# A change to a kernel

A Trainium2 kernel in raw Bass. Each change is traced through the code before it is run; then its result is given, and at the end why.

## The inputs

From the reference program:

~~~python
kernel_name = 'mk_vit_tower_cls_d2_tok_img1024_r4_108501'
~~~

The reference program's inputs, by name, type and shape:

~~~text
x: float32 [8, 1, 512, 256]
cls_tok: float32 [1, 1, 256]
L0_tok_w_qkv: float32 [768, 256]
L0_tok_b_qkv: float32 [768]
L0_tok_w_out: float32 [256, 256]
L0_tok_b_out: float32 [256]
L0_attn_W_alpha_w: float32 [256, 256]
L0_attn_W_alpha_b: float32 [256]
L0_attn_W_B_w: float32 [256, 256]
L0_attn_W_B_b: float32 [256]
L0_attn_W_C_w: float32 [256, 256]
L0_attn_W_C_b: float32 [256]
L0_attn_D_param: float32 [256]
L0_attn_ln_w: float32 [256]
L0_attn_ln_b: float32 [256]
L0_ffn_w1: float32 [1024, 256]
L0_ffn_conv_w: float32 [1024, 1, 3]
L0_ffn_conv_b: float32 [1024]
L0_ffn_w2: float32 [256, 1024]
L1_attn_W_in: float32 [1024, 256]
L1_attn_conv_w: float32 [512, 1, 4]
L1_attn_conv_b: float32 [512]
L1_attn_A_log: float32 [512, 16]
L1_attn_W_dt: float32 [512, 64]
L1_attn_b_dt: float32 [512]
L1_attn_W_B: float32 [16, 256]
L1_attn_W_C: float32 [16, 256]
L1_attn_W_out: float32 [256, 512]
L1_ffn_w_gate: float32 [1024, 256]
L1_ffn_w_up: float32 [1024, 256]
L1_ffn_w_down: float32 [256, 1024]
~~~

## The kernel

This version passes the check below. Parts that the changes do not touch are left out, as marked.

~~~python
from contextlib import ExitStack
import numpy as np
import concourse.bass as bass
from concourse import mybir
F32 = mybir.dt.float32
BF16 = mybir.dt.bfloat16
ALU = mybir.AluOpType
ACT = mybir.ActivationFunctionType
AX_X = mybir.AxisListType.X
RADD = bass.bass_isa.ReduceOp.add
B, S, D = 8, 512, 256
T = S + 1
P = 128
KT = D // P
H, HD = 16, 16
HG = 4
NG = H // HG
QT = S // P
HID = 1024
HT = HID // P
DI, NS, DTR = 512, 16, 64
DT = DI // P
PAIR = 2
TURNS = B // PAIR
EPS = 1e-5
QMAX = 127.0
ROUND = 1.5 * 2.0 ** 23
SPLIT = T // 2 + 1
CHUNKS = ((0, P), (P, P), (SPLIT, P), (SPLIT + P, P), (2 * P, 1))
BANK = 512
ROWS_MAX = 6 * HD
KROWS = ROWS_MAX + 3
Q_PARTS = (0, 0, 1, 0, 1, 2)
K_PARTS = (0, 1, 0, 2, 1, 0)
VEC = {}
# ... lines 36 to 41 left out
NVEC = _n
SETUP_POOL = 6
SETUP_DVE = 6 + 5 + 2 + 15 + 1
DVE_TILES = 5
POOL_F = (1, 2, 4, 5, 7)
POOL_G = (0, 2, 3, 5, 6)
def tile_count(shared, p, c):
    mine = [k for k in range(HT) if (k in shared) == (c in shared)]
    return p * len(mine) + mine.index(c) + 1
Q_STEPS = (3, 3, 4, 5)
GU_ORDER = ["G0", "G1"] + [n for c in range(HT - 2) for n in (f"G{c + 2}", f"U{c}")] + [f"U{HT - 2}", f"U{HT - 1}"]
def plan_fills():
    order = []
    def each(*names):
        for p in range(PAIR):
            order.extend((n, p) for n in names)
    def ln(q):
        each(f"mean{q}")
        each(f"var{q}")
    def quantiser(q):
        each(f"T{q}")
        each(f"I{q}", f"S{q}")
# ... lines 64 to 85 left out
FILLS = {}
for _i, _f in enumerate(plan_fills()):
    FILLS[_f] = (_i % 4, _i // 4)
NFILL = [sum(1 for s, _ in FILLS.values() if s == k) for k in range(4)]
NGRP = PAIR * NG
HEADS = PAIR * H
LAG_ST, LAG_PV = 6, 10
M_TILE = 1
STEPS = HEADS + LAG_PV
O_STEP = LAG_PV + H + 3
def plan_units():
    u = []
    for s in range(STEPS):
        for t in range(QT):
            if s < HEADS:
                u.append(("S", s, t))
            if t == M_TILE and s % HG == 0 and 0 < s <= HEADS:
                u.append(("M", s // HG - 1))
        if s in (O_STEP, O_STEP + 1):
            u.append(("O", 0, s - O_STEP))
    u += [("O", 1, 0), ("O", 1, 1)]
    return u
UNITS = {k: i for i, k in enumerate(plan_units())}
def build(nc, x, w, scratch, out):
    with ExitStack() as ctx:
        def sb(name, shape, dt=F32):
            return ctx.enter_context(nc.sbuf_tensor(name, shape, dt))
        signals = []
        def signal(name):
            signals.append(ctx.enter_context(nc.semaphore(name)))
            return signals[-1]
# ... lines 117 to 125 left out
        wout = sb("wout", [P, DT, D])
# ... lines 127 to 134 left out
        ident = sb("ident", [P, P])
# ... lines 136 to 146 left out
        big = sb("big", [P, 2 * (2 * HT * T + 16)])
# ... lines 148 to 159 left out
        def big8(p, n):
            o = p * 2 * W8 + n * W8
            return big[:, o:o + W8].rearrange("p (c t) -> p c t", c=HT)
        def big_un(p):
            o = p * 2 * W8
            return big[:, o:o + KT * T].rearrange("p (c t) -> p c t", c=KT)
        def big_sq(p):
            o = p * 2 * W8 + KT * T
            return big[:, o:o + KT * T].rearrange("p (c t) -> p c t", c=KT)
        def big4(p, n):
            o = p * 2 * W8 + 2 * KT * T + n * DT * T
            return big[:, o:o + DT * T].rearrange("p (c t) -> p c t", c=DT)
        def mid2(p, n):
            o = p * 4 * DT * T + n * KT * T
            return mid[:, o:o + KT * T].rearrange("p (c t) -> p c t", c=KT)
        def mid1(p, n):
            o = p * 4 * DT * T + n * T
            return mid[:, o:o + T]
        def mid4(p, n):
            o = p * 4 * DT * T + n * DT * T
            return mid[:, o:o + DT * T].rearrange("p (c t) -> p c t", c=DT)
        def mid_bf(p, n, c):
            o = p * 4 * DT * T + n * KT * T
            return mid[:, o:o + c * T // 2 + c % 2].bitcast(BF16)[:, 0:c * T].rearrange("p (c t) -> p c t", c=c)
        W4 = DT * S
        def st(n, i):
            o = (0, 3)[n] * W4 + i % (3, 2)[n] * W4
            return big[:, o:o + W4].rearrange("p (c t) -> p c t", c=DT)
        def c_row(i):
            o = 5 * W4 + (i % 2) * S
            return big[:, o:o + S]
        psum = ctx.enter_context(nc.psum_tensor("psum", [P, 8 * BANK], F32))
        def slot(name, p, rows=P):
            s, _ = FILLS[name, p]
            o = s * 2 * BANK + BANK - SPLIT
            return psum[0:rows, o:o + T]
        def flat_slot(name, p):
            s, _ = FILLS[name, p]
            return psum[:, s * 2 * BANK:s * 2 * BANK + BANK]
        def chunk(name, p, c):
            s, _ = FILLS[name, p]
            bank = psum[:, s * 2 * BANK:s * 2 * BANK + len(CHUNKS) * P].rearrange("p (c m) -> p c m", m=P)
            return bank[:, c]
        def unit(key):
            b = UNITS[key] % 3
            return psum[:, b * BANK:(b + 1) * BANK]
        def st_unit(v):
            o = (3 + 2 * (v % 2)) * BANK
            return psum[:, o:o + 2 * BANK].rearrange("p (k q) -> p k q", k=2)
        pv_bank = psum[:, 7 * BANK:8 * BANK]
        y_psum = psum[:, 0:4 * BANK].rearrange("p (c t) -> p c t", c=DT)
        c_psum = psum[:, 6 * BANK:7 * BANK]
        b_psum = psum[:, 7 * BANK:8 * BANK]
        def a_psum(j):
            o = (4 + j % 2) * BANK
            return psum[:, o:o + BANK]
        turn_start = ctx.enter_context(nc.semaphore("turn_start"))
        pe_done, act_done, dve_done, pool_done = (
            ctx.enter_context(nc.semaphore(f"{n}_done")) for n in ("pe", "act", "dve", "pool"))
        weights_in = ctx.enter_context(nc.semaphore("weights_in"))
        raw_in = ctx.enter_context(nc.semaphore("raw_in"))
        setup_pool = ctx.enter_context(nc.semaphore("setup_pool"))
        setup_dve = ctx.enter_context(nc.semaphore("setup_dve"))
        setup_act = ctx.enter_context(nc.semaphore("setup_act"))
        stored = ctx.enter_context(nc.semaphore("stored"))
        x_in = [ctx.enter_context(nc.semaphore(f"x_in{p}")) for p in range(PAIR)]
# ... lines 226 to 282 left out
        dt_ready = signal("dt_ready")
        dtx_ready = signal("dtx_ready")
        b_spread = signal("b_spread")
        c_spread = signal("c_spread")
        bc_first = signal("bc_first")
        first_full = signal("first_full")
        first_copied = signal("first_copied")
        first_state = signal("first_state")
        decay = signal("decay")
        c_copied = signal("c_copied")
        b_used = signal("b_used")
        scanned = signal("scanned")
        hc_ready = signal("hc_ready")
        y_summed = signal("y_summed")
        gated = signal("gated")
        h3_ready = signal("h3_ready")
        g_copied = signal("g_copied")
        g_pool = signal("g_pool")
        g_dve = signal("g_dve")
        g_silu = signal("g_silu")
        prod = signal("prod")
# ... lines 304 to 308 left out
        def col(name, k=0):
            return vec[:, VEC[name] + k:VEC[name] + k + 1]
        def q_of(q, p):
            return q * PAIR + p + 1
        def ln_of(q, p):
            return q_of(max(q - 1, 0), p)
        numbers = [sig.num for sig in signals]
        signal_range = range(min(numbers), max(numbers) + 1)
        def q_step(q, p, n):
            return PAIR * sum(Q_STEPS[:q]) + p * Q_STEPS[q] + n
        def q_inverse(q, p):
            return q_step(q, p, 4 if q == 3 else 2)
# ... lines 321 to 349 left out
        def wait_full(eng, name, p):
            s, n = FILLS[name, p]
            eng.wait_ge(full[s], n + 1)
# ... lines 353 to 355 left out
            def load_x(turn):
                for p in range(PAIR):
                    sp.dma_start(xin[:, p], x[turn * PAIR + p].rearrange("k p q -> p k q")).then_inc(x_in[p], 16)
# ... lines 359 to 371 left out
                def store_parts(p):
                    sp.wait_ge(qk_high, 4 * p + 4)
                    sp.wait_ge(qk_rest, 12 * p + 12)
                    sp.dma_start(scratch[p].rearrange("c t p q -> p c t q"), parts[p]).then_inc(parts_stored[p], 16)
                def stack_half(t):
                    for n, part in enumerate(Q_PARTS):
                        sp.dma_start(q_stack[HD * n:HD * n + HD, 8 * t:8 * t + 8, :],
                                     scratch[0, part, t].rearrange("(h d) q -> d h q", d=HD)).then_inc(stacked[0][t], 16)
                def stack_quarter(j):
                    r0 = j % 2 * HG * HD
                    for dst, slots, t0 in ((q_stack, Q_PARTS, 0), (k_stack, K_PARTS, 2)):
                        for n, part in enumerate(slots):
                            sp.dma_start(
                                dst[HD * n:HD * n + HD, HG * j:HG * j + HG, :],
                                scratch[1, part, t0 + j // 2, r0:r0 + HG * HD].rearrange(
                                    "(h d) q -> d h q", d=HD)).then_inc(stacked[1][j], 16)
                def stack_max(g):
                    sp.wait_ge(unit_free, UNITS["M", g] + 1)
                    h0 = HG * (g % NG)
                    for c in range(3):
                        sp.dma_start(q_stack[ROWS_MAX + c:ROWS_MAX + c + 1, h0:h0 + HG, :],
                                                   nm_rows[:, c, :]).then_inc(nm_stacked, 16)
# ... lines 394 to 422 left out
        def _(pe):
# ... lines 424 to 426 left out
            with pe.Fori(0, TURNS) as i:
                pe.wait_ge(turn_start, i + 1)
                pe.nop(nofuse=True)
                def slot_free(name, p):
                    s, n = FILLS[name, p]
                    if n:
                        sig, k = readers[in_slot[s, n - 1]]
                        pe.wait_ge(sig, k)
                def fill(name, p, products, rows=P):
                    slot_free(name, p)
                    o = slot(name, p, rows)
                    for a, b in ((0, SPLIT), (SPLIT, T)):
                        for n, (lhs, rhs) in enumerate(products):
                            mm = nc.tensor.matmul(o[:, a:b], lhs, rhs[:, a:b], start=(n == 0),
                                                  stop=(n == len(products) - 1))
                    mm.then_inc(full[FILLS[name, p][0]], 1)
                def layer_norm(q, stream):
                    for p in range(PAIR):
                        if q == 2:
                            pe.wait_ge(h1_ready, 2 * p + 2)
                        elif q == 3:
                            pe.wait_ge(h_ready, 2 * p + 2)
                        elif q == 4:
                            pe.wait_ge(h3_ready, 2 * p + 2)
                        else:
                            pe.wait_ge(cls_ready, p + 1)
                            pe.wait_ge(unit_free, UNITS["O", p, 1] + 1)
                        fill(f"mean{q}", p, [(mean_w[:, :], stream(p)[:, k]) for k in range(KT)])
                    for p in range(PAIR):
                        pe.wait_ge(ln_squared, ln_of(q, p))
                        sq = big_sq(p) if q == 3 else mid2(p, 2)
                        fill(f"var{q}", p, [(mean_w[:, :], sq[:, k]) for k in range(KT)])
                def token_maxima(q):
                    for p in range(PAIR):
                        pe.wait_ge(absmax_part, q_of(q, p))
                        slot_free(f"T{q}", p)
                        for c, (t0, n) in enumerate(CHUNKS):
                            mm = nc.tensor.transpose(chunk(f"T{q}", p, c)[0:n, :], mid1(p, 6)[:, t0:t0 + n], ident[:, :])
                        mm.then_inc(full[FILLS[f"T{q}", p][0]], 1)
                def token_rows(q):
                    for p in range(PAIR):
                        for name, which, step in (("I", 2, q_inverse(q, p)), ("S", 3, q_step(q, p, Q_STEPS[q]))):
                            pe.wait_ge(q_scale, step)
                            slot_free(f"{name}{q}", p)
                            o = slot(f"{name}{q}", p)
                            for c, (t0, n) in enumerate(CHUNKS):
                                mm = nc.tensor.matmul(o[:, t0:t0 + n], tok[0:n, p, which, c:c + 1].broadcast_to([n, P]),
                                                      ident[0:n, 0:n], start=True, stop=True)
                            mm.then_inc(full[FILLS[f"{name}{q}", p][0]], 1)
# ... lines 476 to 495 left out
                def unit_ready(key):
                    if UNITS[key] >= 3:
                        pe.wait_ge(unit_free, UNITS[key] - 2)
                def scores(h, t):
                    if t == 0 and h < H and h % 8 == 0:
                        pe.wait_ge(stacked[0][h // 8], 12 * 16)
                    if t == 0 and h >= H and h % HG == 0:
                        pe.wait_ge(stacked[1][h % H // HG], 12 * 16)
                    unit_ready(("S", h, t))
                    nc.tensor.matmul(unit(("S", h, t)), q_stack[0:ROWS_MAX, h % H, t * P:(t + 1) * P],
                                                  k_stack[0:ROWS_MAX, h % H, :], start=True, stop=True).then_inc(
                                                      unit_full, 1)
                def shifted(h, t):
                    v = 2 * h + t // 2
                    if h % HG == 0 and t == 0:
                        pe.wait_ge(nm_stacked, 48 * (h // HG + 1))
                    if t % 2 == 0 and v >= 2:
                        pe.wait_ge(probs_ready, v - 1)
                    mm = nc.tensor.matmul(st_unit(v)[:, t % 2], k_stack[0:KROWS, h % H, t * P:(t + 1) * P],
                                          q_stack[0:KROWS, h % H, :], start=True, stop=True)
                    if t % 2:
                        mm.then_inc(st_full, 1)
                def values(g, t):
                    if t == 0:
                        pe.wait_ge(probs_ready, 2 * HG * (g + 1))
                        if g:
                            pe.wait_ge(o_copied, g)
                    for j in range(HG):
                        mm = nc.tensor.matmul(pv_bank[32 * j:32 * j + 32, :], vaug[:, g // NG, t, HG * (g % NG) + j],
                                              probs[:, g % 2, j, t], start=(t == 0), stop=(t == QT - 1))
                    if t == QT - 1:
                        mm.then_inc(pv_done, 1)
                def project(p, c):
                    pe.wait_ge(o_normed, NG * (p + 1))
                    unit_ready(("O", p, c))
                    for g in range(NG):
                        mm = nc.tensor.matmul(unit(("O", p, c)), wo[:, g, c * P:(c + 1) * P], onorm[:, g],
                                              start=(g == 0), stop=(g == NG - 1))
                    mm.then_inc(unit_full, 1)
                for s in range(STEPS):
                    for t in range(QT):
# ... lines 537 to 542 left out
                        if t == M_TILE and s % HG == 0 and 0 < s <= HEADS:
# ... lines 544 to 546 left out
                            nc.tensor.transpose(unit(("M", g))[0:HG * QT, 0:P], negmax[:, g % 2],
                                                ident[:, :]).then_inc(unit_full, 1)
                    if s in (O_STEP, O_STEP + 1):
                        project(0, s - O_STEP)
# ... lines 551 to 588 left out
                for p in range(PAIR):
                    for c in range(DT):
                        fill(f"z{c}", p, [(wz[:, k, c * P:(c + 1) * P], big_un(p)[:, k]) for k in range(KT)])
                pe.wait_ge(z_silu, DT * PAIR)
                pe.wait_ge(bc_split, 6 * PAIR)
                pe.wait_ge(bc_first, 1)
                nc.tensor.matmul(c_psum[:, 0:PAIR * 32], ones96[:, :], bc0[:, :, :].rearrange("p b r -> p (b r)"),
                                 start=True, stop=True).then_inc(first_full, 1)
                def spread_row(k, r, o):
                    return nc.tensor.matmul(o, sel[:, r:r + 1].broadcast_to([96, P]), bcp[:, k // NS, 1:T],
                                            start=True, stop=True)
                def spread_b(k):
                    if k:
                        pe.wait_ge(b_used, k)
                    spread_row(k, k % NS, b_psum).then_inc(b_spread, 1)
                def spread_c(k):
                    if k:
                        pe.wait_ge(c_copied, k)
                    else:
                        pe.wait_ge(first_copied, 1)
                    spread_row(k, NS + k % NS, c_psum).then_inc(c_spread, 1)
                def add_y(k):
                    n = k % NS
                    pe.wait_ge(hc_ready, k + 1)
                    if n == 0 and k:
                        pe.wait_ge(gated, k // NS)
                    for c in range(DT):
                        mm = nc.tensor.matmul(y_psum[:, c], ident[:, :], st(1, k)[:, c], start=(n == 0),
                                              stop=(n == NS - 1))
                    mm.then_inc(y_summed, 1)
                spread_b(0)
                spread_c(0)
                spread_b(1)
                for k in range(PAIR * NS):
                    if k + 2 < PAIR * NS:
                        spread_b(k + 2)
                    if k + 1 < PAIR * NS:
                        spread_c(k + 1)
                    if k:
                        add_y(k - 1)
                add_y(PAIR * NS - 1)
                pe.wait_ge(gated, PAIR)
                pe.wait_ge(c_copied, NS * PAIR)
                pe.wait_ge(b_used, NS * PAIR)
                pe.wait_ge(scanned, DT * NS * PAIR)
                for p in range(PAIR):
                    for c in range(KT):
                        fill(f"w{c}", p, [(wout[:, k, c * P:(c + 1) * P], mid4(p, 0)[:, k]) for k in range(DT)])
                layer_norm(4, lambda p: hres[:, p])
                token_maxima(2)
                token_rows(2)
                for p in range(PAIR):
                    pe.wait_ge(q_ready, q_of(2, p))
                    for name in GU_ORDER:
                        wt, c = (wg if name[0] == "G" else wu), int(name[1])
                        fill(name, p, [(wt[:, k, c * P:(c + 1) * P], mid_bf(p, 1, 2)[:, k]) for k in range(KT)])
                token_maxima(3)
                token_rows(3)
# ... lines 647 to 654 left out
        def _(act):
            def run(o, a, func, **kw):
                return nc.scalar.activation(o, a, func, **kw)
            def load_ln_exp():
                nc.scalar.preload_act_table_set("natural_log_exp_and_others")
# ... lines 660 to 663 left out
            with act.Fori(0, TURNS) as i:
                act.wait_ge(turn_start, i + 1)
                act.nop(nofuse=True)
                def copy_rows(q):
                    for p in range(PAIR):
                        for n, name in enumerate(("I", "S")):
                            wait_full(act, f"{name}{q}", p)
                            run(mid1(p, 8 + n), slot(f"{name}{q}", p), ACT.Copy).then_inc(rows_copied, 1)
                def layer_norm(q):
                    for p in range(PAIR):
                        act.wait_ge(ln_centered, ln_of(q, p))
                        xc = big_un(p) if q == 3 else mid2(p, 0)
                        sq = big_sq(p) if q == 3 else mid2(p, 2)
                        run(sq, xc, ACT.Square).then_inc(ln_squared, 1)
                    if q == 0:
                        rstd(0, "var0", 14, scale=1.0 + EPS, bias=eps_sq[:, 0:1])
                        rstd(1, "var0", 15, bias=eps[:, 0:1])
                    else:
                        rstd(q, f"var{q}", 14, bias=eps[:, 0:1])
                def rstd(n, name, row, **kw):
                    for p in range(PAIR):
                        wait_full(act, name, p)
                        run(mid1(p, row), slot(name, p), ACT.Ln, **kw).then_inc(ln_rstd, 1)
                    for p in range(PAIR):
                        act.wait_ge(ln_rstd, 2 * PAIR * n + p + 1)
                        run(mid1(p, row), mid1(p, row), ACT.Exp, scale=-0.5).then_inc(ln_rstd, 1)
                load_ln_exp()
                for p in range(PAIR):
                    for c, name in enumerate(("q0", "q1", "k0", "k1")):
                        wait_full(act, name, p)
                        run(parts[p][:, 0, c], flat_slot(name, p), ACT.Identity,
                            bias=col("bq" if c < 2 else "bk", c % 2)).then_inc(qk_high, 1)
                act.wait_ge(parts_stored[0], 16)
                for t in range(2):
# ... lines 698 to 702 left out
                for s in range(LAG_ST, STEPS + 2):
                    h = s - LAG_ST
                    r, k = divmod(s - LAG_PV - HG + 1, HG)
                    for u in range(2):
# ... lines 707 to 715 left out
                        if r >= 0 and k == 0 and u == 1:
                            act.wait_ge(pv_done, r + 1)
                            if r:
                                act.wait_ge(o_normed, r)
                            run(osb[:, :], pv_bank, ACT.Copy).then_inc(o_copied, 1)
                    if r >= 0 and k == 1:
                        act.wait_ge(l_shuffled, r + 1)
# ... lines 723 to 747 left out
                for s in range(PAIR * HT + 5):
                    p, c = divmod(s, HT)
                    if s < PAIR * HT and c in POOL_F:
                        wait_full(act, f"f{c}", p)
                        run(big8(p, 0)[:, c], slot(f"f{c}", p), ACT.Copy).then_inc(f_copied, 1)
                    p, c = divmod(s - 2, HT)
                    if 0 <= p < PAIR:
                        act.wait_ge(f_pool if c in POOL_F else f_dve, tile_count(POOL_F, p, c))
                        run(big8(p, 1)[:, c], big8(p, 0)[:, c], ACT.Identity, bias=col("cb", c),
                                     scale=col("cw", 3 * c + 1)).then_inc(f_mid, 1)
# ... lines 758 to 764 left out
                for p in range(PAIR):
                    for c in range(DT):
                        wait_full(act, f"d{c}", p)
                        run(mid4(p, 2)[:, c], slot(f"d{c}", p), ACT.Identity, bias=col("bdt", c)).then_inc(sp_pre, 1)
                    act.wait_ge(sp_pre, DT * (p + 1))
                    run(mid4(p, 3), mid4(p, 2), ACT.Abs).then_inc(sp_act, 1)
                def first_tap(p, c):
                    wait_full(act, f"x{c}", p)
                    run(mid4(p, 0)[:, c], slot(f"x{c}", p), ACT.Identity, bias=col("mb", c),
                                  scale=col("mw", 4 * c + 3)).then_inc(m_tap0, 1)
                for p in range(PAIR):
                    act.wait_ge(sp_act, p + 1)
                    run(mid4(p, 3), mid4(p, 3), ACT.Exp, scale=-1.0).then_inc(sp_act, 1)
                for p in range(PAIR):
                    first_tap(0, 2 * p)
                    first_tap(0, 2 * p + 1)
                    act.wait_ge(sp_act, PAIR + p + 1)
                    run(big4(p, 0), mid4(p, 3), ACT.Ln, bias=1.0).then_inc(sp_act, 1)
                nc.scalar.preload_act_table(ACT.Silu)
                for c in range(DT):
                    first_tap(1, c)
                    act.wait_ge(m_tap, 3 * c + 3)
                    run(mid4(0, 0)[:, c], mid4(0, 0)[:, c], ACT.Silu).then_inc(m_silu, 1)
                for c in range(DT):
                    wait_full(act, f"z{c}", 0)
                    run(mid4(0, 1)[:, c], slot(f"z{c}", 0), ACT.Silu).then_inc(z_silu, 1)
                    act.wait_ge(m_tap, 3 * (DT + c) + 3)
                    run(mid4(1, 0)[:, c], mid4(1, 0)[:, c], ACT.Silu).then_inc(m_silu, 1)
                for c in range(DT):
                    wait_full(act, f"z{c}", 1)
                    run(mid4(1, 1)[:, c], slot(f"z{c}", 1), ACT.Silu).then_inc(z_silu, 1)
                load_ln_exp()
                act.wait_ge(first_full, 1)
                run(first[:, :, :].rearrange("p b r -> p (b r)"), c_psum[:, 0:PAIR * 32], ACT.Copy).then_inc(
                    first_copied, 1)
                act.wait_ge(dt_ready, PAIR)
                act.wait_ge(bc_split, 6 * PAIR)
                for p in range(PAIR):
                    for n in range(NS):
                        k = NS * p + n
                        for c in range(DT):
                            j = DT * k + c
                            if j >= 2:
                                act.wait_ge(scanned, j - 1)
                            run(a_psum(j), mid4(p, 2)[:, c, 1:T], ACT.Exp,
                                         scale=aneg[:, c * NS + n:c * NS + n + 1]).then_inc(decay, 1)
                            if c == 1:
                                if k >= 2:
                                    act.wait_ge(hc_ready, k - 1)
                                act.wait_ge(c_spread, k + 1)
                                run(c_row(k), c_psum, ACT.Copy).then_inc(c_copied, 1)
                layer_norm(4)
                nc.scalar.preload_act_table(ACT.Silu)
                copy_rows(2)
                for s in range(PAIR * HT + 2):
                    p, c = divmod(s, HT)
                    if s < PAIR * HT and c in POOL_G:
                        wait_full(act, f"G{c}", p)
                        run(big8(p, 0)[:, c], slot(f"G{c}", p), ACT.Copy).then_inc(g_copied, 1)
                    p, c = divmod(s - 2, HT)
                    if p >= 0:
                        act.wait_ge(g_pool if c in POOL_G else g_dve, tile_count(POOL_G, p, c))
                        run(big8(p, 0)[:, c], big8(p, 0)[:, c], ACT.Silu).then_inc(g_silu, 1)
                copy_rows(3)
# ... lines 829 to 832 left out
        def _(dve):
            V = nc.vector
            def affine2(o, a, s1, s2, op0, op1=ALU.bypass):
                return V.tensor_scalar(o, a, s1, s2, op0, op1)
            def over_channels(row, tiles=KT):
                return row.unsqueeze(1).broadcast_to([P, tiles, T])
# ... lines 839 to 850 left out
            for n, raw in enumerate(raws):
                V.tensor_reduce(wsum[:, n:n + 1], raw, AX_X, ALU.add, apply_absolute_value=True).then_inc(setup_dve, 1)
                done += 1
            dve.wait_ge(setup_pool, SETUP_POOL + 1)
# ... lines 855 to 876 left out
            with dve.Fori(0, TURNS) as i:
                dve.wait_ge(turn_start, i + 1)
                dve.nop(nofuse=True)
                def layer_norm(q, stream):
                    xc = [big_un(p) if q == 3 else mid2(p, 0) for p in range(PAIR)]
                    for p in range(PAIR):
                        wait_full(dve, f"mean{q}", p)
                        V.tensor_tensor(xc[p], stream(p), over_channels(slot(f"mean{q}", p)),
                                        ALU.subtract).then_inc(ln_centered, 1)
                    for p in range(PAIR):
                        dve.wait_ge(ln_rstd, 2 * PAIR * q + PAIR + p + 1)
                        o = mid2(p, 1) if q == 0 else xc[p]
                        V.tensor_tensor(o, xc[p], over_channels(mid1(p, 14)), ALU.mult).then_inc(ln_normed, 1)
                    if q == 0:
                        for p in range(PAIR):
                            dve.wait_ge(ln_rstd, 3 * PAIR + p + 1)
                            V.tensor_tensor(xc[p], xc[p], over_channels(mid1(p, 15)), ALU.mult).then_inc(ln_normed, 1)
                def absmax(q, p, a):
                    V.tensor_reduce(mid1(p, 6), a.rearrange("p c t -> p t c"), AX_X, ALU.max,
                                    apply_absolute_value=True).then_inc(absmax_part, 1)
                def scales(q, p):
                    wait_full(dve, f"T{q}", p)
# ... lines 899 to 906 left out
                    def next_step(ins):
                        nonlocal n
                        ins.then_inc(q_scale, 1)
                        n += 1
                        dve.wait_ge(q_scale, q_step(q, p, n))
# ... lines 912 to 923 left out
                def quantise(q, p, a, y, o, tiles):
                    dve.wait_ge(rows_copied, 2 * q_of(q, p) - 1)
                    n = DVE_TILES if tiles == HT else tiles
                    V.tensor_tensor(y[:, 0:n], a[:, 0:n], over_channels(mid1(p, 8), n), ALU.mult).then_inc(q_scaled, 1)
                    dve.wait_ge(q_scaled, q_of(q, p))
                    if n < tiles:
                        affine2(o[:, 0:n], y[:, 0:n], ROUND, ROUND, ALU.add, ALU.subtract).then_inc(q_first, 1)
                        dve.wait_ge(pool_scaled, PAIR * (q // 2) + p + 1)
                    rest = slice(n if n < tiles else 0, tiles)
                    affine2(o[:, rest], y[:, rest], ROUND, ROUND, ALU.add, ALU.subtract).then_inc(q_ready, 1)
                def add_ffn(f, name):
                    for p in range(PAIR):
                        dve.wait_ge(rows_copied, 2 * q_of(2 * f + 1, p))
                        for c in range(KT):
                            wait_full(dve, f"{name}{c}", p)
                            V.tensor_tensor(mid2(p, 2)[:, c], slot(f"{name}{c}", p), mid1(p, 9), ALU.mult).then_inc(
                                res_scaled, 1)
                        for c in range(KT):
                            dve.wait_ge(res_scaled, 2 * PAIR * f + 2 * p + c + 1)
                            V.tensor_tensor(hres[:, p, c], hres[:, p, c], mid2(p, 2)[:, c], ALU.add).then_inc(
                                h_ready, 1)
# ... lines 945 to 947 left out
                def split_qk(p, c, name):
                    k = 4 * p + c
                    hi, mi, lo = (parts[p][:, n, c] for n in range(3))
                    dve.wait_ge(qk_high, k + 1)
                    V.scalar_tensor_tensor(out=qkf[:, p, c], in0=flat_slot(name, p),
                                           scalar=col("bq" if c < 2 else "bk", c % 2), in1=hi, op0=ALU.add,
                                           op1=ALU.subtract).then_inc(qk_rest, 1)
                    dve.wait_ge(qk_rest, 3 * k + 1)
                    V.tensor_copy(mi, qkf[:, p, c]).then_inc(qk_rest, 1)
                    dve.wait_ge(qk_rest, 3 * k + 2)
                    V.tensor_tensor(lo, qkf[:, p, c], mi, ALU.subtract).then_inc(qk_rest, 1)
# ... lines 959 to 967 left out
                def take_max(h, t):
                    dve.wait_ge(unit_full, UNITS["S", h, t] + 1)
                    k = h % HG * QT + t
                    if k == 0 and h >= 2 * HG:
                        dve.wait_ge(unit_full, UNITS["M", h // HG - 2] + 1)
                    V.tensor_reduce(negmax[:, h // HG % 2, k:k + 1], unit(("S", h, t)), AX_X, ALU.max,
                                    negate=True).then_inc(unit_free, 1)
                def split_max(g):
                    whole, rest = (unit(("M", g))[0:HG * QT, P * n:P * n + P] for n in range(2))
                    dve.wait_ge(unit_full, UNITS["M", g] + 1)
                    if g:
                        dve.wait_ge(nm_stacked, 48 * g)
                    V.tensor_copy(nm_rows[:, 0], whole).then_inc(nm_done, 1)
                    dve.wait_ge(nm_done, 3 * g + 1)
                    V.tensor_tensor(rest, whole, nm_rows[:, 0], ALU.subtract).then_inc(nm_done, 1)
                    dve.wait_ge(nm_done, 3 * g + 2)
                    V.tensor_copy(nm_rows[:, 1], rest).then_inc(nm_done, 1)
                    dve.wait_ge(nm_done, 3 * g + 3)
                    V.tensor_tensor(nm_rows[:, 2], rest, nm_rows[:, 1], ALU.subtract).then_inc(unit_free, 1)
# ... lines 987 to 1074 left out
                V.tensor_tensor(bc0[:, :, :], sel[:, :].unsqueeze(1).broadcast_to([96, PAIR, 32]),
                                bcp[:, :, 0:1].broadcast_to([96, PAIR, 32]), ALU.mult).then_inc(bc_first, 1)
                for p in range(PAIR):
                    dve.wait_ge(sp_act, PAIR + p + 1)
                    affine2(big4(p, 1), mid4(p, 3), 1.0, 1.0, ALU.add, ALU.subtract).then_inc(sp_round, 1)
                for p in range(PAIR):
                    for c in range(DT):
# ... lines 1082 to 1090 left out
                for p in range(PAIR):
                    flat = mid4(p, 2).rearrange("p c t -> p (c t)")
                    dve.wait_ge(sp_sum, 2 * p + 2)
                    V.scalar_tensor_tensor(out=flat, in0=flat, scalar=0.0,
                                                       in1=big4(p, 1).rearrange("p c t -> p (c t)"),
                                                       op0=ALU.max, op1=ALU.add).then_inc(dt_ready, 1)
                dve.wait_ge(dt_ready, PAIR)
                def spread(k):
                    dve.wait_ge(b_spread, k + 1)
                    if k >= 3:
                        dve.wait_ge(hc_ready, k - 2)
                    V.tensor_tensor(st(0, k), mid4(k // NS, 3)[:, :, 1:T],
                                    b_psum.unsqueeze(1).broadcast_to([P, DT, S]), ALU.mult).then_inc(b_used, 1)
                def gate(p):
                    dve.wait_ge(y_summed, NS * (p + 1))
                    V.tensor_tensor(mid4(p, 0)[:, :, 1:T], y_psum, mid4(p, 1)[:, :, 1:T], ALU.mult).then_inc(gated, 1)
                dve.wait_ge(first_copied, 1)
                for p in range(PAIR):
                    V.tensor_tensor(bxc0[:, p], first[:, p, 0:NS], first[:, p, NS:2 * NS], ALU.mult).then_inc(
                        first_state, 1)
                dve.wait_ge(first_state, PAIR)
                V.tensor_reduce(s0[:, :], bxc0[:, :, :], AX_X, ALU.add).then_inc(first_state, 1)
                dve.wait_ge(dtx_ready, PAIR)
                dve.wait_ge(first_state, PAIR + 1)
                for p in range(PAIR):
                    x0 = mid4(p, 3)[:, :, 0]
                    V.tensor_tensor(b0[:, p], x0.unsqueeze(1).broadcast_to([P, NS, DT]),
                                    first[:, p, 0:NS].unsqueeze(2).broadcast_to([P, NS, DT]), ALU.mult).then_inc(
                                        first_state, 1)
                    V.scalar_tensor_tensor(out=mid4(p, 0)[:, :, 0], in0=x0, scalar=s0[:, p:p + 1],
                                           in1=mid4(p, 1)[:, :, 0], op0=ALU.mult, op1=ALU.mult).then_inc(first_state, 1)
                dve.wait_ge(first_state, 3 * PAIR + 1)
                spread(0)
                for k in range(PAIR * NS):
                    p, n = divmod(k, NS)
                    if k + 1 < PAIR * NS:
                        spread(k + 1)
                    if n == 1 and p:
                        gate(p - 1)
                    dve.wait_ge(b_used, k + 1)
                    for c in range(DT):
                        dve.wait_ge(decay, DT * k + c + 1)
                        V.tensor_tensor_scan(st(0, k)[:, c], a_psum(DT * k + c), st(0, k)[:, c], b0[:, p, n, c:c + 1],
                                             ALU.mult, ALU.add).then_inc(scanned, 1)
                gate(PAIR - 1)
                for p in range(PAIR):
                    for c in range(KT):
                        wait_full(dve, f"w{c}", p)
                        V.tensor_tensor(hres[:, p, c], hres[:, p, c], slot(f"w{c}", p), ALU.add).then_inc(h3_ready, 1)
                layer_norm(4, lambda p: hres[:, p])
                for p in range(PAIR):
                    dve.wait_ge(ln_normed, q_of(4, p))
                    absmax(2, p, mid2(p, 0))
                for p in range(PAIR):
# ... lines 1145 to 1172 left out
        def _(pool):
            G = nc.gpsimd
            G.memset(ident[:, :], 0.0).then_inc(setup_pool, 1)
            G.memset(sel[:, :], 0.0).then_inc(setup_pool, 1)
            pool.wait_ge(setup_pool, 2)
            G.affine_select(out=ident[:, :], in_=ident[:, :], compare_op=ALU.not_equal, fill=1.0, base=0,
                            pattern=[[-1, P]], channel_multiplier=1).then_inc(setup_pool, 1)
            for c in range(3):
                pool.wait_ge(setup_pool, 3 + c)
                G.affine_select(out=sel[:, :], in_=sel[:, :], compare_op=ALU.not_equal, fill=1.0, base=-32 * c,
                                pattern=[[-1, 32]], channel_multiplier=1).then_inc(setup_pool, 1)
            pool.wait_ge(setup_dve, 11)
            G.partition_all_reduce(wtot[:, :], wsum[:, :], P, RADD).then_inc(setup_pool, 1)
            pool.wait_ge(setup_dve, SETUP_DVE)
            with pool.Fori(0, TURNS) as i:
                pool.wait_ge(turn_start, i + 1)
                pool.nop(nofuse=True)
                G.memset(k_stack[ROWS_MAX:KROWS, :, :], 1.0).then_inc(pads, 1)
                pool.wait_ge(pads, 1)
                G.memset(vaug[:, :, :, :, HD:32].rearrange("p b k h e -> p (b k h) e"), 1.0).then_inc(pads, 1)
                for g in range(NGRP):
                    pool.wait_ge(l_inverse, 2 * g + 2)
                    r = onorm[:, g % NG]
                    G.tensor_tensor(lsum[:, :], lsum[:, :], r, ALU.mult).then_inc(o_steps, 1)
                    pool.wait_ge(o_steps, 3 * g + 1)
                    G.tensor_scalar(lsum[:, :], lsum[:, :], -1.0, 2.0, ALU.mult, ALU.add).then_inc(o_steps, 1)
                    G.tensor_tensor(r, osb[:, :], r, ALU.mult).then_inc(o_steps, 1)
                    pool.wait_ge(o_steps, 3 * g + 3)
                    G.tensor_tensor(r, r, lsum[:, :], ALU.mult).then_inc(o_normed, 1)
                for p in range(PAIR):
                    if p == 0:
                        pool.wait_ge(pv_done, NGRP)
                    G.memset(mid2(p, 3)[:, :, 0:1], 0.0).then_inc(pads, 1)
                for p in range(PAIR):
                    pool.wait_ge(rows_copied, 2 * q_of(0, p))
                    for c in POOL_F:
                        pool.wait_ge(f_copied, tile_count(POOL_F, p, c))
                        G.tensor_tensor(big8(p, 0)[:, c], big8(p, 0)[:, c], mid1(p, 9), ALU.mult).then_inc(f_pool, 1)
                for p in range(PAIR):
                    pool.wait_ge(rows_copied, 2 * q_of(1, p) - 1)
                    G.tensor_tensor(
                        big8(p, 0)[:, DVE_TILES:], big8(p, 1)[:, DVE_TILES:],
                        mid1(p, 8).unsqueeze(1).broadcast_to([P, HT - DVE_TILES, T]), ALU.mult).then_inc(pool_scaled, 1)
                for p in range(PAIR):
                    e, u1 = mid4(p, 3), big4(p, 1)
                    pool.wait_ge(sp_round, p + 1)
                    G.tensor_tensor(u1, e, u1, ALU.subtract).then_inc(sp_sum, 1)
                    pool.wait_ge(sp_act, 2 * PAIR + p + 1)
                    pool.wait_ge(sp_sum, 2 * p + 1)
                    G.tensor_tensor(u1, big4(p, 0), u1, ALU.add).then_inc(sp_sum, 1)
                for p in range(PAIR):
                    pool.wait_ge(dt_ready, p + 1)
                    pool.wait_ge(m_silu, DT * (p + 1))
                    G.tensor_tensor(mid4(p, 3), mid4(p, 2), mid4(p, 0), ALU.mult).then_inc(dtx_ready, 1)
                for p in range(PAIR):
                    for n in range(NS):
                        k = NS * p + n
                        pool.wait_ge(scanned, DT * (k + 1))
                        pool.wait_ge(c_copied, k + 1)
                        if k >= 2:
                            pool.wait_ge(y_summed, k - 1)
                        G.tensor_tensor(st(1, k), st(0, k), c_row(k).unsqueeze(1).broadcast_to([P, DT, S]), ALU.mult).then_inc(
                            hc_ready, 1)
                for p in range(PAIR):
                    pool.wait_ge(rows_copied, 2 * q_of(2, p))
                    for c in POOL_G:
                        pool.wait_ge(g_copied, tile_count(POOL_G, p, c))
                        G.tensor_tensor(big8(p, 0)[:, c], big8(p, 0)[:, c], mid1(p, 9), ALU.mult).then_inc(g_pool, 1)
                for p in range(PAIR):
                    pool.wait_ge(rows_copied, 2 * q_of(3, p) - 1)
                    G.tensor_tensor(
                        big8(p, 0)[:, DVE_TILES:], big8(p, 1)[:, DVE_TILES:],
                        mid1(p, 8).unsqueeze(1).broadcast_to([P, HT - DVE_TILES, T]), ALU.mult).then_inc(pool_scaled, 1)
                pool.wait_ge(pool_scaled, 2 * PAIR)
                pool.drain().then_inc(pool_done, 1)
_WEIGHTS = ["w1", "w2", "wg", "wu", "wd", "wq", "wk", "wv", "wo", "wa", "wB", "wC", "wx", "wz", "wbc", "wout", "wdt",
            "vec", "bv"]
def kernel(**inputs):
# ... lines 1251 to 1287 left out
    x = nc.dram_tensor("in_x", (B, KT, P, S), F32, kind="ExternalInput").ap()
    w = {}
    for name in _WEIGHTS:
        arrays[f"in_{name}"] = _np.ascontiguousarray(ws[name])
        w[name] = nc.dram_tensor(f"in_{name}", ws[name].shape, F32, kind="ExternalInput").ap()
    scratch = nc.dram_tensor("scratch", (PAIR, 3, 4, P, S), BF16, kind="Internal").ap()
    out = nc.dram_tensor("out_0", (B, KT, P, T), F32, kind="ExternalOutput").ap()
# ... lines 1295 to 1299 left out
~~~

## The check

Each version is built for the chip and then run in the instruction-level simulator with its race detector on. The run must end, and the outputs must be finite and agree with the reference within bounds. A version can fail by a data race, a semaphore race, a deadlock, NaN or inf, wrong values, a read of memory that it has not written, or a refusal by the build. The simulator fills memory that was never written with NaN and refuses most reads of bytes that still belong to an earlier tile.

## Change 1, to the kernel above

~~~diff
--- before.py
+++ after.py
@@ -93,6 +93,8 @@
 M_TILE = 1
 STEPS = HEADS + LAG_PV
 O_STEP = LAG_PV + H + 3
+TAIL_DVE = 2
+TAIL_ORDER = (2, 0, 3, 1)
 def plan_units():
     u = []
     for s in range(STEPS):
@@ -188,6 +190,11 @@
         def c_row(i):
             o = 5 * W4 + (i % 2) * S
             return big[:, o:o + S]
+        def b_row(i):
+            o = 5 * W4 + 2 * S + (i % 2) * S
+            return big[:, o:o + S]
+        def b_dve(k):
+            return DT - 1 - k % 2
         psum = ctx.enter_context(nc.psum_tensor("psum", [P, 8 * BANK], F32))
         def slot(name, p, rows=P):
             s, _ = FILLS[name, p]
@@ -291,6 +298,11 @@
         decay = signal("decay")
         c_copied = signal("c_copied")
         b_used = signal("b_used")
+        b_copied = signal("b_copied")
+        b_pool = signal("b_pool")
+        tail_pool = signal("tail_pool")
+        tail_dve = signal("tail_dve")
+        y_tail = signal("y_tail")
         scanned = signal("scanned")
         hc_ready = signal("hc_ready")
         y_summed = signal("y_summed")
@@ -599,7 +611,7 @@
                                             start=True, stop=True)
                 def spread_b(k):
                     if k:
-                        pe.wait_ge(b_used, k)
+                        pe.wait_ge(b_copied, k)
                     spread_row(k, k % NS, b_psum).then_inc(b_spread, 1)
                 def spread_c(k):
                     if k:
@@ -626,14 +638,25 @@
                         spread_c(k + 1)
                     if k:
                         add_y(k - 1)
-                add_y(PAIR * NS - 1)
-                pe.wait_ge(gated, PAIR)
+                pe.wait_ge(gated, PAIR - 1)
+                pe.wait_ge(scanned, DT * NS * PAIR)
+                def project(p, c):
+                    fill(f"w{c}", p, [(wout[:, k, c * P:(c + 1) * P], mid4(p, 0)[:, k]) for k in range(DT)])
+                project(0, 0)
+                for n, c in enumerate(TAIL_ORDER):
+                    if c < TAIL_DVE:
+                        pe.wait_ge(tail_pool, c + 1)
+                    else:
+                        pe.wait_ge(tail_dve, c - TAIL_DVE + 1)
+                    nc.tensor.matmul(y_psum[:, c], ident[:, :], st(1, PAIR * NS - 1)[:, c], start=False,
+                                     stop=True).then_inc(y_tail, 1)
                 pe.wait_ge(c_copied, NS * PAIR)
-                pe.wait_ge(b_used, NS * PAIR)
-                pe.wait_ge(scanned, DT * NS * PAIR)
-                for p in range(PAIR):
-                    for c in range(KT):
-                        fill(f"w{c}", p, [(wout[:, k, c * P:(c + 1) * P], mid4(p, 0)[:, k]) for k in range(DT)])
+                pe.wait_ge(b_copied, NS * PAIR)
+                pe.wait_ge(tail_dve, DT - TAIL_DVE)
+                project(0, 1)
+                pe.wait_ge(gated, PAIR - 1 + DT)
+                project(1, 0)
+                project(1, 1)
                 layer_norm(4, lambda p: hres[:, p])
                 token_maxima(2)
                 token_rows(2)
@@ -799,6 +822,12 @@
                     first_copied, 1)
                 act.wait_ge(dt_ready, PAIR)
                 act.wait_ge(bc_split, 6 * PAIR)
+                def copy_b(k):
+                    if k >= 2:
+                        act.wait_ge(b_pool, k - 1)
+                    act.wait_ge(b_used, k + 1)
+                    run(b_row(k), b_psum, ACT.Copy).then_inc(b_copied, 1)
+                copy_b(0)
                 for p in range(PAIR):
                     for n in range(NS):
                         k = NS * p + n
@@ -813,6 +842,8 @@
                                     act.wait_ge(hc_ready, k - 1)
                                 act.wait_ge(c_spread, k + 1)
                                 run(c_row(k), c_psum, ACT.Copy).then_inc(c_copied, 1)
+                                if k + 1 < PAIR * NS:
+                                    copy_b(k + 1)
                 layer_norm(4)
                 nc.scalar.preload_act_table(ACT.Silu)
                 copy_rows(2)
@@ -1099,11 +1130,23 @@
                     dve.wait_ge(b_spread, k + 1)
                     if k >= 3:
                         dve.wait_ge(hc_ready, k - 2)
-                    V.tensor_tensor(st(0, k), mid4(k // NS, 3)[:, :, 1:T],
-                                    b_psum.unsqueeze(1).broadcast_to([P, DT, S]), ALU.mult).then_inc(b_used, 1)
+                    m = b_dve(k)
+                    V.tensor_tensor(st(0, k)[:, 0:m], mid4(k // NS, 3)[:, 0:m, 1:T],
+                                    b_psum.unsqueeze(1).broadcast_to([P, m, S]), ALU.mult).then_inc(b_used, 1)
                 def gate(p):
                     dve.wait_ge(y_summed, NS * (p + 1))
                     V.tensor_tensor(mid4(p, 0)[:, :, 1:T], y_psum, mid4(p, 1)[:, :, 1:T], ALU.mult).then_inc(gated, 1)
+                def finish_scan():
+                    k = PAIR * NS - 1
+                    dve.wait_ge(c_copied, k + 1)
+                    dve.wait_ge(y_summed, k - 1)
+                    for c in range(TAIL_DVE, DT):
+                        dve.wait_ge(scanned, DT * k + c + 1)
+                        V.tensor_tensor(st(1, k)[:, c], st(0, k)[:, c], c_psum, ALU.mult).then_inc(tail_dve, 1)
+                    for n, c in enumerate(TAIL_ORDER):
+                        dve.wait_ge(y_tail, n + 1)
+                        V.tensor_tensor(mid4(PAIR - 1, 0)[:, c, 1:T], y_psum[:, c], mid4(PAIR - 1, 1)[:, c, 1:T],
+                                        ALU.mult).then_inc(gated, 1)
                 dve.wait_ge(first_copied, 1)
                 for p in range(PAIR):
                     V.tensor_tensor(bxc0[:, p], first[:, p, 0:NS], first[:, p, NS:2 * NS], ALU.mult).then_inc(
@@ -1130,9 +1173,11 @@
                     dve.wait_ge(b_used, k + 1)
                     for c in range(DT):
                         dve.wait_ge(decay, DT * k + c + 1)
+                        if c == b_dve(k):
+                            dve.wait_ge(b_pool, k + 1)
                         V.tensor_tensor_scan(st(0, k)[:, c], a_psum(DT * k + c), st(0, k)[:, c], b0[:, p, n, c:c + 1],
                                              ALU.mult, ALU.add).then_inc(scanned, 1)
-                gate(PAIR - 1)
+                finish_scan()
                 for p in range(PAIR):
                     for c in range(KT):
                         wait_full(dve, f"w{c}", p)
@@ -1224,15 +1269,31 @@
                     pool.wait_ge(dt_ready, p + 1)
                     pool.wait_ge(m_silu, DT * (p + 1))
                     G.tensor_tensor(mid4(p, 3), mid4(p, 2), mid4(p, 0), ALU.mult).then_inc(dtx_ready, 1)
-                for p in range(PAIR):
-                    for n in range(NS):
-                        k = NS * p + n
-                        pool.wait_ge(scanned, DT * (k + 1))
-                        pool.wait_ge(c_copied, k + 1)
-                        if k >= 2:
-                            pool.wait_ge(y_summed, k - 1)
-                        G.tensor_tensor(st(1, k), st(0, k), c_row(k).unsqueeze(1).broadcast_to([P, DT, S]), ALU.mult).then_inc(
-                            hc_ready, 1)
+                def spread_pool(k):
+                    m = b_dve(k)
+                    if k >= 3:
+                        pool.wait_ge(hc_ready, k - 2)
+                    pool.wait_ge(b_copied, k + 1)
+                    G.tensor_tensor(st(0, k)[:, m:DT], mid4(k // NS, 3)[:, m:DT, 1:T],
+                                    b_row(k).unsqueeze(1).broadcast_to([P, DT - m, S]), ALU.mult).then_inc(b_pool, 1)
+                pool.wait_ge(dtx_ready, PAIR)
+                spread_pool(0)
+                spread_pool(1)
+                for k in range(PAIR * NS - 1):
+                    pool.wait_ge(scanned, DT * (k + 1))
+                    pool.wait_ge(c_copied, k + 1)
+                    if k >= 2:
+                        pool.wait_ge(y_summed, k - 1)
+                    G.tensor_tensor(st(1, k), st(0, k), c_row(k).unsqueeze(1).broadcast_to([P, DT, S]), ALU.mult).then_inc(
+                        hc_ready, 1)
+                    if k + 2 < PAIR * NS:
+                        spread_pool(k + 2)
+                k = PAIR * NS - 1
+                pool.wait_ge(c_copied, k + 1)
+                pool.wait_ge(y_summed, k - 1)
+                for c in range(TAIL_DVE):
+                    pool.wait_ge(scanned, DT * k + c + 1)
+                    G.tensor_tensor(st(1, k)[:, c], st(0, k)[:, c], c_row(k), ALU.mult).then_inc(tail_pool, 1)
                 for p in range(PAIR):
                     pool.wait_ge(rows_copied, 2 * q_of(2, p))
                     for c in POOL_G:
~~~

### Trace

1. Hunks in order.
- Constants `TAIL_DVE = 2`, `TAIL_ORDER = (2, 0, 3, 1)`.
- `b_row(i)` in `big`; `b_dve(k)` gives 3 for even k, 2 for odd k.
- Signals `b_copied`, `b_pool`, `tail_pool`, `tail_dve`, `y_tail`.
- PE `spread_b` waits on `b_copied` instead of `b_used`; `b_psum` is bank 7.
- PE tail: `add_y(31)` replaced by four matmuls into `y_psum` (banks 0 to 3), with `project(p, c)` fills around them; final waits changed.
- ACT `copy_b(k)`: `b_psum` to `b_row(k)`, called before and inside the loop.
- DVE `spread` writes channels `0:m`; `finish_scan` added, reading `c_psum` (bank 6) and `y_psum`.
- DVE scan waits on `b_pool`; `gate(PAIR - 1)` replaced.
- POOL `spread_pool` writes channels `m:DT`; the loop ends at k = 30; tail for c = 0, 1.

2. Does `b_row` fit, and is it free? `W4` = 2048. `st` covers 0 to 10240, `c_row` 10240 to 11264, `b_row` 11264 to 12288, inside `big` of 2·(2·8·513+16) = 16448 columns. `W8` is not printed; half of `big` per p gives 2·W8 = 8224. Then `big4(1, 0)` spans 10276 to 12328 and contains `b_row`. Its last printed reader is POOL's second `sp_sum` step, and `dt_ready` follows `dve.wait_ge(sp_sum, 2 * p + 2)`. `act.wait_ge(dt_ready, PAIR)` precedes `copy_b(0)`, which closes it.

3. Operands. POOL reads `b_row` and `c_row` in SBUF, never PSUM. Each new DVE instruction has one PSUM input. The signals are made between other `signal` calls, so they lie inside `signal_range`.

4. Bank 7. The Trainium skill (PSUM — Partial Sum Buffer) states that two engines on one bank and quadrant collide, reads against reads included. For row k: PE writes, DVE reads after `b_spread >= k + 1`, ACT reads after `b_used >= k + 1`, PE writes row k+1 after `b_copied >= k + 1`. k = 0: values 1, 1, 1. k = 31: 32, 32, and the final `pe.wait_ge(b_copied, NS * PAIR)`. The three engines take turns.

5. `b_row` reuse. `copy_b(k)` overwrites the slot that `spread_pool(k - 2)` read; that instruction makes `b_pool` = k−1, the value awaited. `spread_pool(k)` reads after `b_copied >= k + 1`. Its write to `st(0, k)`, slot k % 3, follows `hc_ready >= k - 2`, the product that read slot (k−3) % 3. Calls cover k = 0, 1, then 2 to 31 from loop trips 0 to 29; trip 30 skips. The scan awaits `b_pool >= k + 1` at c = m: c = 3 for k = 0, c = 2 for k = 31. All four channels are written before they are scanned.

6. Can the loop lock? ACT trip k: decays c = 0, 1 need `scanned >= 4k - 1` and `4k`; `c_row(k)` needs `hc_ready >= k - 1`, `c_spread >= k + 1`; `copy_b(k + 1)` needs `b_pool >= k`, `b_used >= k + 2`.
- `b_used` = k+2 comes from `spread(k + 1)`, at the start of DVE trip k, needing `b_spread >= k + 2`.
- PE issues `spread_b(k + 1)` in its trip k−1 after `b_copied >= k + 1`, from ACT trip k−1. Before it stands `add_y(k - 3)`, needing `hc_ready >= k - 2`.
- `spread_c(k)` follows in the same PE trip and needs `c_copied >= k`, ACT trip k−1.
- `b_pool` = k+1, needed in DVE trip k, follows POOL's product k−2 and `b_copied >= k + 1`.
Start: `spread_b(0)`, `spread(0)`, `copy_b(0)`, `spread_b(1)`, `spread(1)`, two decays, `c_row(0)`, `copy_b(1)`, `spread_pool(1)`. At k = 17, `gate(0)` needs `add_y(15)` in PE trip 16, behind `spread_b(18)`, which needs `copy_b(17)` from ACT trip 16. Every dependence points to an earlier trip, so no cycle forms.

7. Tail counts. `hc_ready` and `y_summed` end at 31; no printed wait asks for 32. `gated` is 1 after `gate(0)`, plus 4 gives 5 = `PAIR - 1 + DT`. The tail writes `st(1, 31)`, slot 1, after `y_summed >= 30`, the end of `add_y(29)`. DVE reads `c_psum` after `c_copied >= 32`, and `tail_dve >= 2` releases bank 6 before `project(0, 1)`.

8. Where does `project(0, 0)` write? A slot s occupies `s * 2 * BANK + BANK - SPLIT`, with `SPLIT` = 257: columns 255 to 511 of bank 2s and 0 to 255 of bank 2s+1. At this call the image-1 sum lies open in banks 0 to 3, and bank 6 is released only by waits placed after the call. Only s = 2, banks 4 and 5 (`a_psum`), is free, by `scanned >= 128`. The order of the w fills is in the part of `plan_fills` that is left out, and the diff does not touch it.

9. What do the printed lines say about s? `FILLS` gives slot i % 4, and `each` appends names in multiples of `PAIR`. The four w fills are followed by mean4 (2), var4 (2), T2 (2), I2/S2 (4), and everything before is issued in loops over p. Fills added through `each` give `("w0", 0)` an even index, so s is 0 or 2. Counting in program order from printed names: q0, q1, k0, k1 (8), mean0 and var0 (4), mean2 to var3 (8), quantisers 0 and 1 (12), f (16), the first down projection (4), d, x, z (24), total 76, which is 0 mod 4. Fills that are not printed, the value fills and the B/C fills among them, decide between 0 and 2.

10. Case s = 0. `project(0, 0)` would write banks 0 and 1 with `start=True` over the open sum, and DVE would read `y_psum[:, 0]` before `slot("w0", 0)`: wrong values, or a flagged access. Case s = 2 gives w1 of image 0 s = 3, then s = 0 and 1 for image 1, if listed as issued. The printed waits match exactly this: `scanned` guards banks 4 and 5; `c_copied`, `b_copied`, `tail_dve` guard banks 6 and 7 before `project(0, 1)`; `gated >= 5` guards banks 0 to 3 before `project(1, 0)` and also its input `mid4(1, 0)`. Any other assignment leaves a bank unguarded.

11. Tail accumulation under s = 2. The `start=True` clears bits in banks 4 and 5 only; the tail matmuls with `start=False` add onto bits set by `add_y(16)`. Each c has its own bank. DVE reads bank c after `y_tail >= n + 1`, same order 2, 0, 3, 1, while PE writes other banks. The inner `project` redefines the attention helper after its last use. `mid4(0, 0)` is ready by `gated >= 1`.

12. Weighing. No printed line gives a certain fault. The riskiest new access is `project(0, 0)` while the y sum is open; `pe.wait_ge(scanned, DT * NS * PAIR)` closes it if its slot is 2, which the printed waits fit but do not prove. With slot 0 the expected failure would be corrupted sums, or a flagged access. The forecast is a pass, with that doubt.

Verdict before the run: it passes the check (chance of passing: 72 in 100).

### Result

The version passed the check. It also gave the right result on a Trainium2 chip.

## Why change 1 passed

A near version failed with a data race:

~~~text
PsumBankConflict: PSUM bank conflict (core 0): DVE READ(psum) and the earlier Activation READ(psum) both use PSUM bank 7, partitions 0-31, and nothing orders them: the earlier instruction is Activation instruction #233 and engine DVE is only synchronized with Activation instructions through #232.
Prior Instruction I-2750 : ACT Activation wait:S[b_spread]>=1 out=[dt.float32@big_set+11264:[[16448, 128], [1, 512]]] in=[dt.float32@psum_set+3584:[[4096, 128], [1, 512]], 0, 1, 0] func=ActivationFunctionType.Copy  update:S[b_copied]++1
[cut]
~~~

From that version to this one:

~~~diff
--- before.py
+++ after.py
@@ -612,5 +612,4 @@
                 def spread_b(k):
                     if k:
-                        pe.wait_ge(b_used, k)
                         pe.wait_ge(b_copied, k)
                     spread_row(k, k % NS, b_psum).then_inc(b_spread, 1)
@@ -653,5 +652,4 @@
                                      stop=True).then_inc(y_tail, 1)
                 pe.wait_ge(c_copied, NS * PAIR)
-                pe.wait_ge(b_used, NS * PAIR)
                 pe.wait_ge(b_copied, NS * PAIR)
                 pe.wait_ge(tail_dve, DT - TAIL_DVE)
@@ -828,5 +826,5 @@
                     if k >= 2:
                         act.wait_ge(b_pool, k - 1)
-                    act.wait_ge(b_spread, k + 1)
+                    act.wait_ge(b_used, k + 1)
                     run(b_row(k), b_psum, ACT.Copy).then_inc(b_copied, 1)
                 copy_b(0)
@@ -1141,5 +1139,5 @@
                 def finish_scan():
                     k = PAIR * NS - 1
-                    dve.wait_ge(c_spread, k + 1)
+                    dve.wait_ge(c_copied, k + 1)
                     dve.wait_ge(y_summed, k - 1)
                     for c in range(TAIL_DVE, DT):
~~~

The weakest place is bank 7, `b_psum`, which gains a second reader: ScalarE's `copy_b(k)` beside VectorE's `spread(k)`. The rule comes from the Trainium skill (PSUM — Partial Sum Buffer): two engines on one bank and quadrant at once collide, reads against reads included. The message enforces the same rule.

`act.wait_ge(b_used, k + 1)` puts the copy after `spread(k)`, and `pe.wait_ge(b_copied, k)` holds the next row until that copy ends. PE, DVE and ACT therefore take turns.

The near version had `act.wait_ge(b_spread, k + 1)`, so both readers started on the same PE increment. I-2750 is `copy_b(0)`: it waits on `b_spread>=1`, reads PSUM at 3584 = 7·512, writes `big` at 11264 = 5·2048 + 2·512, which is `b_row(0)`, and increments `b_copied`. The DVE read is not named; it is likely `spread(0)`. Before the change DVE was the only reader of `b_psum` in the scan loop.

Bank 6 has the same shape. `finish_scan` reads `c_psum` after `dve.wait_ge(c_copied, k + 1)`, which is ACT's copy of row 31. The near version waited on `c_spread` there, but `finish_scan` stands after the last scan's wait for `decay >= 128`, which ACT raises after that copy in its program order; the printed message reports bank 7 only, and no run shows a conflict on bank 6. The near version was not run on a chip.

The trace in hindsight. Step 4 decided it, quoting the `b_used` and `b_copied` waits on bank 7; step 7 closed bank 6 with `c_copied >= 32`.

Step 6 is false in "Every dependence points to an earlier trip": `copy_b(k + 1)` in ACT trip k needs `b_used >= k + 2` from DVE trip k. No cycle forms because `spread(k + 1)` opens that trip, ahead of its scans.

Step 2 guessed `W8` wrongly: each of the `HT` channels of `big8` is `T` wide, so `W8` = 8·513 = 4104 and 2·W8 = 8208, not 8224. `big4(1, 0)` then spans 10260 to 12312 and still contains `b_row`, so the conclusion of the step holds. Steps 8 to 11 rested on the left-out part of `plan_fills`. The pass rules out `("w0", 0)` landing on the open sum in banks 0 to 3; slot 2 is likely, though unprinted.

To carry over. When a change gives a PSUM bank and quadrant a second reading engine, check that one reader is ordered after the other's completion rather than both waiting only on the matmul, and that the next matmul into the bank is ordered after both readers.
